# A change to a kernel

A Trainium2 kernel in raw Bass. Each change is traced through the code before it is run; then its result is given, and at the end why.

## The inputs

From the reference program:

~~~python
kernel_name = 'mk_vit_tower_d2_tok_img256_r4_e4b103'
~~~

The reference program's inputs, by name, type and shape:

~~~text
x: float32 [4, 3, 224, 224]
L0_tok_ln1_g: float32 [192]
L0_tok_ln1_b: float32 [192]
L0_tok_W1: float32 [192, 64]
L0_tok_b1: float32 [64]
L0_tok_ln2_g: float32 [64]
L0_tok_ln2_b: float32 [64]
L0_tok_Wp1: float32 [64, 64]
L0_tok_bp1: float32 [64]
L0_tok_lnp_g: float32 [64]
L0_tok_lnp_b: float32 [64]
L0_tok_Wp2: float32 [64, 64]
L0_tok_bp2: float32 [64]
L0_attn_wq: float32 [64, 64]
L0_attn_wk: float32 [64, 64]
L0_attn_wv: float32 [64, 64]
L0_attn_wa: float32 [64, 128]
L0_attn_wg: float32 [64, 64]
L0_attn_wo: float32 [64, 64]
L0_attn_gn_weight: float32 [64]
L0_attn_gn_bias: float32 [64]
L0_attn_bias: float32 [64]
L0_ffn_sW1: float32 [64, 64]
L0_ffn_sb1: float32 [64]
L0_ffn_sW2: float32 [64, 128]
L0_ffn_sb2: float32 [128]
L0_ffn_sW3: float32 [128, 64]
L0_ffn_sb3: float32 [64]
L0_ffn_eW1: float32 [4, 64, 128]
L0_ffn_eb1: float32 [4, 128]
L0_ffn_eW2: float32 [4, 128, 64]
L0_ffn_eb2: float32 [4, 64]
L0_ffn_eW3: float32 [4, 64, 64]
L0_ffn_eb3: float32 [4, 64]
L0_ffn_gW: float32 [64, 4]
L0_ffn_gb: float32 [4]
L1_attn_Q: float32 [8, 32, 64]
L1_attn_K: float32 [8, 32, 64]
L1_attn_VO: float32 [8, 64, 64]
L1_ffn_router_w: float32 [8, 64]
L1_ffn_w1: float32 [8, 64, 64]
L1_ffn_b1: float32 [8, 64]
L1_ffn_w2: float32 [8, 64, 64]
L1_ffn_b2: float32 [8, 64]
~~~

## The kernel

This version passes the check below. Parts that the changes do not touch are left out, as marked.

~~~python
from contextlib import ExitStack
import numpy as np
import concourse.bass as bass
from concourse import mybir
from concourse.alu_op_type import AluOpType as ALU
F32 = mybir.dt.float32
F32R = mybir.dt.float32r
ACT = mybir.ActivationFunctionType
AX = mybir.AxisListType
B, C, IMG, PS = 4, 3, 224, 8
NP = IMG // PS
TOK = NP * NP
HALF = TOK // 2
HCOL = NP // 2
D = 64
FEAT = C * PS * PS
KF = FEAT // 2
REP = 3
EPS = 1e-5
T = 112
NT = TOK // T
HEADS, R = 8, 32
HG = 4
NH = B * HEADS
LEAD = 14
BATCHES = ((0, 1), (2, 3), (4, 5), (6,))
HEAD_HALVES = 2 * NT
RING = 3
PTS = 4
E0, E1 = 4, 8
PAIRS = E1 // 2
GT = 98
NGT = HALF // GT
NQ = 2 * NGT
HROWS = 98
OJ, OC = 2, HCOL // 2
GROUPS = 7
class Tally:
    def __init__(self, start=0):
        self.n, self.reg = start, 0
    def one(self):
        self.n += 1
        return 1
    def now(self):
        return self.reg + self.n
    def next(self):
        return self.reg + self.n + 1
def repeat(engine, start, stop, per, body):
    before = {t: t.n for t in per}
    with engine.Fori(start, stop) as i:
        for t, k in per.items():
            t.reg = (i - start) * k if start else i * k
        body(i)
        for t, k in per.items():
            assert t.n - before[t] == k, (t.n - before[t], k)
    for t, k in per.items():
        t.n, t.reg = before[t] + k * (stop - start), 0
TABLE_A = [("ident", 128), ("w1_t", FEAT), ("c64", D), ("ln1_g", 2), ("ln1_b", 2), ("b1", 1),
# ... lines 59 to 66 left out
TABLE_B = [("ident", 128), ("center", 128), ("mean", 128), ("router", R), ("mw1", PAIRS * 128),
           ("mw2", PAIRS * D), ("mb2", 128), ("sel1", E1 * 128), ("idx1", E1), ("mb1", PAIRS)]
def columns(table):
    at, out = 0, {}
    for name, n in table:
        out[name] = (at, at + n)
        at += n
    return out, at
COLS_A, WIDTH_A = columns(TABLE_A)
EARLY_A = COLS_A["wp1_t"][0]
COLS_B, WIDTH_B = columns(TABLE_B)
def build(nc, x, table_a, table_b, out):
    ctx = ExitStack()
    with ctx:
        def sem(name):
            return ctx.enter_context(nc.semaphore(name))
        def sb(stack, name, shape, dt=F32):
            return stack.enter_context(nc.sbuf_tensor(name, shape, dt))
        wb = sb(ctx, "wb", [128, WIDTH_B])
        H = sb(ctx, "H", [128, B, HALF])
# ... lines 87 to 90 left out
        VB = sb(ctx, "VB", [128, HEADS, 2 * D + 2])
        XV = sb(ctx, "XV", [T, B, NT, D])
# ... lines 93 to 110 left out
        X = sb(patches, "X", [T, C, PS, IMG])
# ... lines 112 to 128 left out
        QKH = sb(reg1, "QKH", [128, 2, B * 2, TOK], F32R)
        QKL = sb(reg1, "QKL", [128, 2, B * 2, TOK], F32R)
        reg2 = ExitStack()
        wa = sb(reg2, "wa", [128, WIDTH_A])
        XF = sb(reg2, "XF", [D, B, TOK])
        sq = sb(reg2, "sq", [128, B, HALF])
# ... lines 135 to 139 left out
        PT = sb(reg2, "PT", [T, PTS, TOK])
        CT = sb(reg2, "CT", [128, HALF])
# ... lines 142 to 144 left out
        OUT = sb(reg2, "OUT", [GT, 2 * B, NQ * D])
# ... lines 146 to 157 left out
        HX = sb(reg1, "HX", [128, B, HALF])
        g1 = sb(reg1, "g1", [128, B, PAIRS, 2, HALF])
        Y = sb(reg1, "Y", [128, B, HALF])
        OT = sb(reg1, "OT", [OJ * NP, B, 2, OC * D])
        reg1.close()
        P = ctx.enter_context(nc.psum_tensor("P", [128, 8, 512], F32))
        def bank(n, w=HALF):
            return P[:, n, 0:w]
        def A(name, rows=128):
            lo, hi = COLS_A[name]
            return wa[0:rows, lo:hi]
        def Bt(name, rows=128):
            lo, hi = COLS_B[name]
            return wb[0:rows, lo:hi]
        def col(name, n=0, rows=128):
            lo = COLS_A[name][0] + n
            return wa[0:rows, lo:lo + 1]
        def square_buf(S):
            return sqm if S == 5 else sq
        def rstd_buf(S):
            return rsm if S == 5 else rs
# ... lines 179 to 186 left out
        w1_full, w1_ready, wp1_full, wp1_ready = sem("w1_full"), sem("w1_ready"), sem("wp1_full"), sem("wp1_ready")
# ... lines 188 to 215 left out
        QK_ORDER = ((0, 0), (1, 0), (0, 1), (1, 1))
        FIRST_RING = ((4, 5), (6, 7))
        LATER_RING = ((3, 4), (5, 6))
        XV_BANK = 7
        BETWEEN = {0: ("qk", 2, 0), 1: ("qk", 2, 1), 2: ("qk", 2, 2), 3: ("qk", 2, 3), 4: ("xv", 1), 5: ("qk", 3, 0),
                   6: ("qk", 3, 1), 7: ("qk", 3, 2), 9: ("qk", 3, 3), 10: ("xv", 2), 11: ("xv", 3)}
        SCORE_BANK, CTX_BANK, OUT_BANK = 3, 6, 7
        MOE1_BANKS = (7, 6)
        GATE_PAIRS = (4, 2)
        TANH_AT = 6
        OUT_PARTS = ((0, 4), (4, OC))
# ... lines 227 to 247 left out
        HID = hid_index()
        WBC_BANKS = (5, 6)
        def hidden_pair(m):
            return 2 * (m % 2) if m < 3 * PAIRS else 0
        def half_in_loop(s, u, c):
            return HEAD_HALVES * s + 2 * u + c
        def last_in_bank(j):
            return 2 if j < 2 else RING
        def block_bank(s):
            return half_in_loop(s, NT - 1, 0) % RING
        def wait_centred(engine, S, b):
            if S == TOK2:
                engine.wait_ge(t0_done, GROUPS)
            elif S == POOL3:
                engine.wait_ge(main_full, b + 1)
            else:
                engine.wait_ge(centred, 4 * (S - GATE) + b + 1)
        def bias_of(S):
            return biasc[:, S - POOL3:S - POOL3 + 1] if S in (POOL3, GATE, MOE0) else None
        def rows_bank(S, b):
            return bank(4 + b if S == MOE0 else b)
        def var_bank(S):
            return {TOK2: 3, MOE0: 0}.get(S, 4)
        def rstd_bank(S, b):
            return bank(4 + b if S == TOK2 else b) if S != MOE0 else rows_bank(S, b)
        def main_bank(S, b):
            return bank((4 if S == GATE else 0) + (b + 1) % B)
        LN, EXP, SILU = "natural_log", "exp_and_others", "silu_and_others"
        @block.sync
        def _(sync):
# ... lines 278 to 280 left out
            sync.wait_ge(pixels_in, 16 * B)
            sync.dma_start(wa[:, EARLY_A:WIDTH_A], table_a[:, EARLY_A:WIDTH_A]).then_inc(wb_in, 16)
            sync.dma_start(wb[:, :], table_b).then_inc(wb_in, 16)
            def features_in(b):
                sync.wait_ge(normed, 4 * ATT + b + 1)
                for h in range(2):
                    sync.dma_start(XF[:, b, h * HALF:(h + 1) * HALF],
                                   xhat[h * D:(h + 1) * D, b, :]).then_inc(xf_in[b], 16)
            def fill_stacks(i, s):
                rows = slice(s * R, (s + 1) * R)
                for dst, src in ((Qs[0:R, s, :], QKH[rows, 0, i, :]), (Qs[R:2 * R, s, :], QKH[rows, 0, i, :]),
                                 (Qs[2 * R:3 * R, s, :], QKL[rows, 0, i, :]),
                                 (Ks[0:R, s, :], QKH[rows, 1, i, :]), (Ks[R:2 * R, s, :], QKL[rows, 1, i, :]),
                                 (Ks[2 * R:3 * R, s, :], QKH[rows, 1, i, :])):
                    sync.dma_start(dst.bitcast(F32), src.bitcast(F32)).then_inc(slot_in[s], 16)
            def fill_values(b, group, s):
                sync.dma_start(XVs[:, s, :], XV[:, b, :, :].rearrange("p t d -> p (t d)")).then_inc(value_in[s], 16)
                sync.dma_start(VBs[:, s, :], VB[:, group * 4 + s, :]).then_inc(value_in[s], 16)
            def rows_to_stack(i, s):
                sync.wait_ge(turn_done, 4 * i + s + 1)
                for r in range(2):
                    sync.dma_start(Qs[96 + r:97 + r, s, :].bitcast(F32), mT[r * NT:(r + 1) * NT, :].bitcast(F32)).then_inc(mrow_in[s], 16)
# ... lines 303 to 317 left out
            def heads(i, b, group):
                for s in range(4):
                    sync.wait_ge(st_full, HEAD_HALVES * (4 * i + s + 1))
                    fill_stacks(i + 1, s)
                    rows_to_stack(i + (s >= 2), (s + 2) % 4)
                    sync.wait_ge(proj_full, 4 * i + s + 1)
                    fill_values(b, group, s)
            def image(b):
                heads(2 * b, b, 1)
                sync.wait_ge(qk_split, 8 * (B - 1))
                heads(2 * b + 1, b + 1, 0)
# ... lines 329 to 341 left out
        def _(scalar):
            scalar.dma_start(wa[:, 0:EARLY_A], table_a[:, 0:EARLY_A]).then_inc(wa_in, 16)
            steps = Tally()
            def deviations(g, p):
                scalar.wait_ge(stats_ready, g + 1)
                nc.scalar.activation(sd[:, p, :], mv[:, p, :, 1], ACT.Sqrt, bias=eps[0:T, :]).then_inc(sd_ready, 1)
            def turned_patches(g, p):
                scalar.wait_ge(turned, g + 1)
                for k in range(2):
                    nc.scalar.activation(xT[:, p, k, :], P[0:KF, 2 * p + k, 0:4 * T], ACT.Identity,
                                         bias=col("ln1_b", k, KF), scale=col("ln1_g", k, KF)).then_inc(xT_ready, 1)
            def tokens_out(g, p):
                scalar.wait_ge(patch_full, g + 1)
                nc.scalar.activation(
                    state.rearrange("p b (j i) -> p b j i", i=NP)[:, :, bass.ds(2 * g, 2), :].rearrange("p b j i -> p j b i"),
                    P[:, 4 + p, 0:2 * T].rearrange("p (j b i) -> p j b i", j=2, b=B), ACT.Identity,
                    bias=b1c[:, :]).then_inc(t0_done, 1)
# ... lines 359 to 364 left out
            def cycle(g, p):
                deviations(g + 1, 1 - p)
                turned_patches(g, p)
                tokens_out(g - 1, 1 - p)
            def two(i):
                cycle(2 * i + 1, 1)
                cycle(2 * i + 2, 0)
            repeat(scalar, 0, 2, {}, two)
            cycle(5, 1)
            turned_patches(6, 0)
            tokens_out(5, 1)
            tokens_out(6, 0)
            def norm(S):
                nc.scalar.preload_act_table_set(LN)
                for b in range(B):
                    wait_centred(scalar, S, b)
                    nc.scalar.activation(square_buf(S)[:, b, :], state[:, b, :] if S == TOK2 else rows_bank(S, b), ACT.Square,
                                         **({} if bias_of(S) is None else dict(bias=bias_of(S)))).then_inc(squared, 1)
                scalar.wait_ge(var_full, S + 1)
                nc.scalar.activation(rstd_buf(S)[:, :], bank(var_bank(S)), ACT.Ln, bias=eps[:, :]).then_inc(act_step, steps.one())
                nc.scalar.preload_act_table_set(EXP)
                scalar.wait_ge(act_step, steps.now())
                nc.scalar.activation(rstd_buf(S)[:, :], rstd_buf(S)[:, :], ACT.Exp, scale=-0.5).then_inc(rstd_ready, 1)
            norm(TOK2)
            norm(POOL3)
            nc.scalar.preload_act_table_set(SILU)
            for b in range(B):
                scalar.wait_ge(normed, 4 * POOL3 + b + 1)
                nc.scalar.activation(act[:, b, :], xhat[:, b, :], ACT.Silu, bias=col("lnp_b"), scale=col("lnp_g"))\
                  .then_inc(silu_ready, 1)
            norm(GATE)
            nc.scalar.preload_act_table_set(SILU)
            for b in range(B):
                scalar.wait_ge(main_full, 2 * B + b + 1)
                nc.scalar.activation(state[:, b, :], bank(b), ACT.Silu).then_inc(silu_ready, 1)
            norm(MOE0)
            for b in range(B):
                scalar.wait_ge(normed, 4 * MOE0 + b + 1)
                for h in range(2):
                    nc.scalar.activation(xs0[0:D, b, h * HALF:(h + 1) * HALF], xhat[h * D:(h + 1) * D, b, :], ACT.Copy)\
                      .then_inc(high_done, 1)
            def exponents(gate, n):
                src, dst = (gate.dif, gate.ex) if n == 0 else (gate.d21, gate.e21)
                nc.scalar.activation(dst, src, ACT.Exp).then_inc(expo_out, 1)
            def hidden(key, dst, func, bias=None, rows=128, width=HALF):
                k = HID[key]
                scalar.wait_ge(hid_full, k + 1)
                nc.scalar.activation(dst, P[0:rows, k % 4, 0:width], func, **({} if bias is None else dict(bias=bias)))\
                  .then_inc(hid_done, 1)
            for b in range(B + 1):
                if b >= 1:
                    c = b - 1
                    if c >= 1:
                        scalar.wait_ge(moe_full, c)
                    if c == 0:
                        scalar.wait_ge(expo_in, 2)
                        exponents(gate0, 1)
                    for p in range(E0 // 2):
                        for h in range(2):
                            hidden(("l2", c, p, h), h2[:, p, h, :], ACT.Relu, col("eb2", p))
                    for h in range(2):
                        hidden(("s2", c, h), s2[:, h, :], ACT.Relu, col("sb2"))
                    hidden(("wT", c), wT0[:, :], ACT.Copy, rows=96)
                if b < B:
                    hidden(("s1", b), s1[:, :], ACT.Relu, col("sb1"))
                    if b == 0:
                        hidden(("l1", 0, 0, 0), h1[:, 0, 0, :], ACT.Relu, col("eb1", 0))
                        scalar.wait_ge(expo_in, 1)
                        exponents(gate0, 0)
                    for e in range(E0):
                        for h in range(2):
                            if b or e or h:
                                hidden(("l1", b, e, h), h1[:, e, h, :], ACT.Relu, col("eb1", e))
            norm(ATT)
            def project_high(n):
                q, g = QK_ORDER[n]
                for h in range(2):
                    scalar.wait_ge(qk_full, 2 * n + h + 1)
                    nc.scalar.activation(QKH[:, q, g, h * HALF:(h + 1) * HALF], bank(FIRST_RING[n % 2][h]), ACT.Copy)\
                      .then_inc(qk_hi, 1)
            def project_raw(b, n):
                q, g = QK_ORDER[n]
                m = 4 * (b - 1) + n
                for h in range(2):
                    scalar.wait_ge(qk_full, 8 * b + 2 * n + h + 1)
                    nc.scalar.activation(QKL[:, q, 2 * b + g, h * HALF:(h + 1) * HALF].bitcast(F32),
                                         bank(LATER_RING[m % 2][h]), ACT.Copy).then_inc(qk_raw, 1)
            def values_out(b):
                scalar.wait_ge(xv_full, b + 1)
                nc.scalar.activation(XV[:, b, :, 0:D - 1],
                                     P[0:T, XV_BANK, 0:NT * D].rearrange("p (t d) -> p t d", d=D)[:, :, 0:D - 1],
                                     ACT.Copy).then_inc(xv_done, 1)
            for n in range(4):
                project_high(n)
            for n in range(4):
                project_raw(1, n)
            values_out(0)
            for kind, *at in BETWEEN.values():
                if kind == "qk":
                    project_raw(*at)
                else:
                    values_out(*at)
            def exp_half(n, s, u, c, first):
                k = HEAD_HALVES * n + 2 * u + c
                scalar.wait_ge(st_full, k + 1)
                if c == 0 and not (first and s == 0 and u < PTS):
                    scalar.wait_ge(av_done, NT * n + (u - 3 if u >= 4 else u - 6 if u == 3 else u - 2))
                nc.scalar.activation(PT[:, u % PTS, c * HALF:(c + 1) * HALF],
                                     P[0:T, SCORE_BANK + half_in_loop(s, u, c) % RING, 0:HALF],
                                     ACT.Exp, scale=float(D) ** -0.5).then_inc(exp_done, 1)
            def context_out(n, first):
                scalar.wait_ge(av_done, 7 * n + 7)
                if not first:
                    scalar.wait_ge(proj_full, n)
                nc.scalar.activation(CT[:, :], bank(6), ACT.Copy).then_inc(ctx_done, 1)
            def four_heads(i, first=False):
                for s in range(4):
                    n = 4 * i + s
                    for q, tiles in enumerate(BATCHES):
                        for u in tiles:
                            for c in range(2):
                                exp_half(n, s, u, c, first)
                        if q == 0 and not (first and s == 0):
                            context_out(n - 1, first and s == 1)
                        if q == 3 and s == 0 and not first:
                            group_out(i - 1)
            def group_out(i):
                scalar.wait_ge(sums, 3 * i + 3)
                nc.scalar.activation(OUT[:, i, :], acc[:, 0, :], ACT.Copy).then_inc(grouped, 1)
            four_heads(0, True)
            repeat(scalar, 1, 8, {}, four_heads)
            context_out(NH - 1, False)
            norm(MOE1)
            nc.scalar.preload_act_table_set("gelu_and_others")
            def gelu(m):
                scalar.wait_ge(pair_full, m + 1)
                n = hidden_pair(m)
                nc.scalar.activation(g1[:, m // PAIRS, m % PAIRS, :, :], P[:, n:n + 2, 0:HALF], ACT.Gelu,
                                     bias=Bt("mb1")[:, m % PAIRS:m % PAIRS + 1]).then_inc(pair_done, 1)
            for m in range(TANH_AT):
                gelu(m)
            scalar.wait_ge(expo_in, 3)
            nc.scalar.activation(gate1.e21, gate1.d21, ACT.Tanh, scale=-0.5).then_inc(expo_out, 1)
            for m in range(TANH_AT, B * PAIRS):
                gelu(m)
            def rows_out_of(b, part):
                c0, c1 = OUT_PARTS[part]
                scalar.wait_ge(out_full, 2 * b + part + 1)
                nc.scalar.activation(OT[:, b, :, :].rearrange("p h (c d) -> p h c d", d=D)[:, :, c0:c1, :],
                                     P[0:OJ * NP, part, 0:(c1 - c0) * 128].rearrange("p (c h d) -> p h c d", h=2, d=D),
                                     ACT.Copy).then_inc(out_done, 1)
            for b in range(B):
                for part in range(2):
                    rows_out_of(b, part)
        @block.gpsimd
        def _(pool):
            for b in range(1, B):
                for n, (q, g) in enumerate(QK_ORDER):
                    for h in range(2):
                        k = 8 * (b - 1) + 2 * n + h
                        cols = (slice(None), q, 2 * b + g, slice(h * HALF, (h + 1) * HALF))
                        pool.wait_ge(qk_raw, k + 1)
                        nc.gpsimd.tensor_copy(QKH[cols], QKL[cols].bitcast(F32)).then_inc(pool_hi, 1)
                        pool.wait_ge(pool_hi, k + 1)
                        nc.gpsimd.tensor_tensor(QKL[cols], QKL[cols].bitcast(F32), QKH[cols].bitcast(F32), ALU.subtract)\
                          .then_inc(qk_split, 1)
            def heads(i, first=False, final=False):
                for s, (dst, a, b_) in enumerate(((acc[:, 0, :], part[:, 0, :], part[:, 1, :]),
                                                  (acc[:, 1, :], acc[:, 0, :], part[:, 2, :]),
                                                  (acc[:, 0, :], acc[:, 1, :], part[:, 0, :]))[0:2 if final else 3], 1):
                    pool.wait_ge(proj_done, 4 * i + s + 1)
                    if s > 1:
                        pool.wait_ge(sums, 3 * i + s - 1)
                    elif not first:
                        pool.wait_ge(grouped, i)
                    nc.gpsimd.tensor_tensor(dst, a, b_, ALU.add).then_inc(sums, 1)
            heads(0, True)
            repeat(pool, 1, 2 * B - 1, {}, heads)
            heads(2 * B - 1, final=True)
            pool.wait_ge(join_full, 1)
            nc.gpsimd.memset(gate1.wsp[:, :, :].bitcast(F32), 0.0).then_inc(rows_cleared, 1)
            for b in range(B):
                pool.wait_ge(normed, 4 * MOE1 + b + 1)
                nc.gpsimd.tensor_tensor(HX[:, b, :], H[:, b, :], xhat[:, b, :], ALU.add).then_inc(base_ready, 1)
        @block.tensor
        def _(pe):
            def mm(dst, lhsT, rhs, start=True, stop=True, **more):
                return nc.tensor.matmul(dst, lhsT, rhs, start=start, stop=stop, **more)
            pe.wait_ge(wa_in, 16)
            w1_t = A("w1_t", D)
            for k in range(2):
                mm(P[0:KF, 7, k * D:(k + 1) * D], w1_t[:, k * KF:(k + 1) * KF], A("c64", D))
            for h in range(2):
                last = mm(P[h * D:(h + 1) * D, 7, FEAT:FEAT + 1], A("c64", D), A("b1", D))
            last.then_inc(w1_full, 1)
            def turn(g, p):
                pe.wait_ge(xn_ready, g + 1)
                for q in range(4):
                    for k in range(2):
                        last = nc.tensor.transpose(P[0:KF, 2 * p + k, q * T:(q + 1) * T], xn[:, p, q, k * KF:(k + 1) * KF],
                                                   A("ident", T)[:, 0:T])
                last.then_inc(turned, 1)
            def project(g, p):
                pe.wait_ge(xT_ready, 2 * g + 2)
                for k in range(2):
                    for h in range(2):
                        last = mm(P[h * D:(h + 1) * D, 4 + p, 0:2 * T], w1c[:, k, :], xT[:, p, k, 2 * T * h:2 * T * (h + 1)],
                                  k == 0, k == 1)
                last.then_inc(patch_full, 1)
            turn(0, 0)
            pe.wait_ge(w1_ready, 1)
            def two(i):
                turn(2 * i + 1, 1)
                project(2 * i, 0)
                turn(2 * i + 2, 0)
                project(2 * i + 1, 1)
            repeat(pe, 0, 3, {}, two)
            project(6, 0)
            def norm(S, source=None, count=None, meanwhile=None):
                if source is not None:
                    for b in range(B):
                        pe.wait_ge(source, count(b))
                        mm(bank(b), Bt("center"), H[:, b, :]).then_inc(centred, 1)
                for b in range(B):
                    pe.wait_ge(squared, B * S + b + 1)
                    last = mm(P[b * R:(b + 1) * R, var_bank(S), 0:HALF], means[:, :], square_buf(S)[:, b, :])
                last.then_inc(var_full, 1)
                if meanwhile is not None:
                    for b in range(B):
                        meanwhile(b)
                pe.wait_ge(rstd_ready, S + 1)
                for b in range(B):
                    if S != TOK2:
                        pe.wait_ge(copied, B * (S - POOL3) + b + 1)
                    rows = slice(b * R, (b + 1) * R)
                    mm(rstd_bank(S, b), spread[rows, :], rstd_buf(S)[rows, :]).then_inc(rstd_full, 1)
            pe.wait_ge(wb_in, 32)
            for h in range(2):
                last = mm(P[h * D:(h + 1) * D, 0, 0:HEADS * D], A("fold", D), A("vo", D))
            last.then_inc(vo_full, 1)
            mm(P[:, 1, 0:128], A("wp1_t"), Bt("center"))
            mm(P[:, 2, 0:128], A("wp2_t"), Bt("center"))
            mm(P[:, 2, 128:256], A("wo_t"), Bt("center"))
            for n, name in enumerate(("bp1", "bp2", "abias")):
                last = mm(P[:, 1, 128 + n:129 + n], Bt("center"), col(name))
            last.then_inc(wp1_full, 1)
            pe.wait_ge(means_set, 1)
            norm(TOK2)
            pe.wait_ge(vb_ready, 1)
            pe.wait_ge(wp1_ready, 1)
            pe.wait_ge(woy_ready, 1)
            for b in range(B):
                pe.wait_ge(normed, 4 * TOK2 + b + 1)
                mm(bank(b), wp1c[:, :], xhat[:, b, :]).then_inc(main_full, 1)
            norm(POOL3)
            for b in range(B):
                pe.wait_ge(silu_ready, b + 1)
                mm(bank(b), wp2c[:, :], act[:, b, :]).then_inc(centred, 1)
            def token_rows(b):
                if b == B - 1:
                    pe.wait_ge(act_step, GATE + 1)
                mm(main_bank(GATE, b), A("wp2"), act[:, b, :]).then_inc(main_full, 1)
            norm(GATE, meanwhile=token_rows)
            for b in range(B):
                pe.wait_ge(normed, 4 * GATE + b + 1)
                mm(bank(b), A("wg"), xhat[:, b, :]).then_inc(main_full, 1)
            pe.wait_ge(h0_ready, B)
            for b in range(B):
                mm(bank(4 + b), Bt("center"), H[:, b, :], True, False)
            for b in range(B):
                pe.wait_ge(silu_ready, B + b + 1)
                mm(bank(4 + b), woyc[:, :], state[:, b, :], False, True).then_inc(centred, 1)
            def gated_rows(b):
                if b == B - 1:
                    pe.wait_ge(act_step, MOE0 + 1)
                mm(main_bank(MOE0, b), woy[:, :], state[:, b, :]).then_inc(main_full, 1)
            norm(MOE0, meanwhile=gated_rows)
            def logits(weights, S):
                for b in range(B):
                    pe.wait_ge(normed, 4 * S + b + 1)
                    last = mm(P[b * R:(b + 1) * R, 4, 0:HALF], weights, xhat[:, b, :])
                last.then_inc(logits_full, 1)
            def turn_logits(gate, n):
                pe.wait_ge(logits_out, n)
                for ct in range(NGT):
                    last = nc.tensor.transpose(P[0:GT, 4, ct * 128:(ct + 1) * 128], gate.lt[:, ct * GT:(ct + 1) * GT], Bt("ident"))
                last.then_inc(logits_turned, 1)
            def bank_of(key, first):
                k = HID[key]
                n, size = k % 4, 4
                if k - size >= first:
                    pe.wait_ge(hid_done, k - size + 1)
                elif k < size:
                    pe.wait_ge(h_ready, B)
                return n
            def gate_rows(n, wsp, b, full):
                for ct in range(NGT):
                    last = nc.tensor.transpose(P[0:96, n, ct * GT:(ct + 1) * GT], wsp[:, ct * B + b, :].bitcast(F32),
                                               Bt("ident", GT)[:, 0:GT])
                last.then_inc(full, 1)
            ew2 = A("ew2").rearrange("p (e n) -> p e n", e=E0)
            ew3 = A("ew3").rearrange("p (e n) -> p e n", e=E0 // 2)
            sw2 = A("sw2").rearrange("p (h n) -> p h n", h=2)
            def first_layer(b):
                mm(bank(bank_of(("s1", b), 0)), A("sw1"), xhat[:, b, :]).then_inc(hid_full, 1)
                pe.wait_ge(split0, 2 * b + 2)
                if b == 0:
                    pe.wait_ge(w0_split, 1)
                for e in range(E0):
                    for h in range(2):
                        n = bank_of(("l1", b, e, h), 0)
                        for part in range(2):
                            last = mm(bank(n), ew1r[:, part, e, :], xs0[:, b, h * HALF:(h + 1) * HALF], part == 0, part == 1)
                        last.then_inc(hid_full, 1)
            def broadcast_gate(sel, rows, n):
                if n >= 2:
                    pe.wait_ge(wbc_done, n - 1)
                mm(bank(WBC_BANKS[n % 2]), sel, rows).then_inc(wbc_full, 1)
            logits(A("gw"), MOE0)
            turn_logits(gate0, 1)
            first_layer(0)
            for b in range(B):
                for p in range(E0 // 2):
                    pe.wait_ge(hid_done, HID["l1", b, 2 * p + 1, 1] + 1)
                    for h in range(2):
                        n = bank_of(("l2", b, p, h), 0)
                        for e in range(2):
                            last = mm(P[e * D:(e + 1) * D, n, 0:HALF], ew2[:, 2 * p + e, :], h1[:, 2 * p + e, h, :])
                        last.then_inc(hid_full, 1)
                pe.wait_ge(hid_done, HID["s1", b] + 1)
                for h in range(2):
                    mm(bank(bank_of(("s2", b, h), 0)), sw2[:, h, :], s1[:, :]).then_inc(hid_full, 1)
                if b == 0:
                    pe.wait_ge(gates_ready, 1)
                gate_rows(bank_of(("wT", b), 0), gate0.wsp, b, hid_full)
                if b + 1 < B:
                    first_layer(b + 1)
                pe.wait_ge(hid_done, HID["wT", b] + 1)
                if b == 0:
                    pe.wait_ge(sel0_ready, 1)
                for m in range(2):
                    broadcast_gate(sel0r[:, 0, m, :], wT0[:, :], E0 * b + m)
                if b >= 1:
                    pe.wait_ge(h_ready, B + b)
                for part in range(2):
                    mm(bank(7), eb3r[:, part, :], wT0[:, :], part == 0, False, skip_group_check=True)
                for h in range(2):
                    mm(P[h * D:(h + 1) * D, 7, 0:HALF], A("sw3"), s2[:, h, :], False, False, skip_group_check=True)
                for m in range(E0):
                    if m + 2 < E0:
                        broadcast_gate(sel0r[:, 1, m, :], wT0[:, :], E0 * b + m + 2)
                    pe.wait_ge(wbc_done, E0 * b + m + 1)
                    h = m % 2
                    last = mm(P[h * D:(h + 1) * D, 7, 0:HALF], ew3[:, m // 2, :], h2[:, m // 2, h, :], False,
                              m // 2 == E0 // 2 - 1, skip_group_check=True)
                last.then_inc(moe_full, 1)
            norm(ATT, h_ready, lambda b: B + b + 1)
            qk = A("qk").rearrange("p (q g h n) -> p q g h n", q=2, g=2, h=2)
            def project_pair(b, n):
                q, g = QK_ORDER[n]
                m = 4 * (b - 1) + n
                for h in range(2):
                    if b == 0:
                        banks = FIRST_RING[n % 2]
                        if n >= 2:
                            pe.wait_ge(qk_lo, 2 * (n - 2) + h + 1)
                    else:
                        banks = LATER_RING[m % 2]
                        if m >= 2:
                            pe.wait_ge(qk_raw, 2 * (m - 2) + h + 1)
                        else:
                            pe.wait_ge(qk_lo, 4 + 2 * m + h)
                    rows = slice(h * D, (h + 1) * D)
                    mm(bank(banks[h]), qk[rows, q, g, h, :], xhat[rows, b, :]).then_inc(qk_full, 1)
            def turn_values(b):
                pe.wait_ge(xf_in[b], 32)
                if b == 0:
                    pe.wait_ge(qk_lo, 8)
                else:
                    pe.wait_ge(xv_done, b)
                if b >= 2:
                    pe.wait_ge(turn_done, 1)
                for t in range(NT):
                    last = nc.tensor.transpose(P[0:T, XV_BANK, t * D:(t + 1) * D], XF[:, b, t * T:(t + 1) * T],
                                               Bt("ident", D)[:, 0:D])
                last.then_inc(xv_full, 1)
            pe.wait_ge(normed, 4 * ATT + 1)
            for n in range(4):
                project_pair(0, n)
            pe.wait_ge(normed, 4 * ATT + B)
            for n in range(4):
                project_pair(1, n)
            turn_values(0)
            pe.wait_ge(ones_set, 1)
            def max_half(i, s, t, c, bank_, back):
                half = HEAD_HALVES * (4 * i + s) + 2 * t + c
                if t == 0 and c == 0:
                    pe.wait_ge(slot_in[s], 96 * (i + 1))
                if back is not None:
                    pe.wait_ge(max_done, half - back + 1)
                mm(P[0:T, bank_, 0:HALF], Qs[0:96, s, t * T:(t + 1) * T], Ks[0:96, s, c * HALF:(c + 1) * HALF]).then_inc(max_full, 1)
            def max_turn(i, s):
                pe.wait_ge(mhl_ready, 4 * i + s + 1)
                nc.tensor.transpose(P[0:2 * NT, 7, 0:T], mhl[:, :].bitcast(F32), Bt("ident", T)[:, 0:T]).then_inc(turn_full, 1)
            def score_half(i, s, u, c, first):
                k = HEAD_HALVES * (4 * i + s) + 2 * u + c
                j = half_in_loop(s, u, c)
                if u == 0 and c == 0:
                    pe.wait_ge(mrow_in[s], 32 * (i + 1))
                if not (first and j < RING):
                    pe.wait_ge(exp_done, k - last_in_bank(j) + 1)
                mm(P[0:T, SCORE_BANK + j % RING, 0:HALF], Ks[:, s, u * T:(u + 1) * T],
                   Qs[:, s, c * HALF:(c + 1) * HALF]).then_inc(st_full, 1)
            def context_tile(i, s, u, first):
                n = 4 * i + s
                if u == 0:
                    pe.wait_ge(value_in[s], 32 * (i + 1))
                    if not first:
                        pe.wait_ge(ctx_done, n)
                pe.wait_ge(exp_done, HEAD_HALVES * n + 2 * u + 2)
                for h in range(2):
                    last = mm(P[h * D:(h + 1) * D, CTX_BANK, 0:HALF], XVs[:, s, u * D:(u + 1) * D], PT[:, u % PTS, h * HALF:(h + 1) * HALF],
                              u == 0, u == NT - 1, skip_group_check=True)
                last.then_inc(av_done, 1)
            def head_out(i, s, first, beside, bank_used):
# ... lines 790 to 795 left out
                W = D + 1
# ... lines 797 to 850 left out
            for b in range(B):
                pe.wait_ge(summed, b + 1)
                for k in range(NGT):
                    for h in range(2):
                        last = mm(P[h * D:(h + 1) * D, 2 + b, k * GT:(k + 1) * GT], OUT[:, 2 * b, (2 * k + h) * D:(2 * k + h + 1) * D],
                                  Bt("ident", GT)[:, 0:GT])
                last.then_inc(join_full, 1)
            norm(MOE1, h_ready, lambda b: 2 * B + b + 1)
            mw1 = Bt("mw1").rearrange("p (e n) -> p e n", e=PAIRS)
            mw2 = Bt("mw2").rearrange("p (e n) -> p e n", e=PAIRS)
            def hidden_layer(m):
                if m >= 2:
                    pe.wait_ge(pair_done, m - 1 if m <= 3 * PAIRS else m)
                for h in range(2):
                    rows = slice(h * D, (h + 1) * D)
                    last = mm(bank(hidden_pair(m) + h), mw1[rows, m % PAIRS, :], xhat[rows, m // PAIRS, :])
                last.then_inc(pair_full, 1)
# ... lines 868 to 880 left out
            def turn_out(b, part):
                if part == 0:
                    pe.wait_ge(h_ready, 3 * B + b + 1)
                if b == 0:
                    pe.wait_ge(pair_done, B * PAIRS)
                else:
                    pe.wait_ge(out_done, 2 * b + part - 1)
                c0, c1 = OUT_PARTS[part]
                for c in range(c0, c1):
                    w = OJ * NP
                    last = nc.tensor.transpose(P[0:w, part, (c - c0) * 128:(c - c0 + 1) * 128], Y[:, b, c * w:(c + 1) * w], Bt("ident"))
                last.then_inc(out_full, 1)
            logits(Bt("router"), MOE1)
# ... lines 894 to 929 left out
        def _(vector):
            steps = Tally()
            def own():
                vector.wait_ge(vec_step, steps.now())
# ... lines 934 to 938 left out
            def pixels(g, q):
                return X.rearrange("p c r w -> p (c r) w")[:, :, bass.ds((q // 2 * HCOL + 2 * g + q % 2) * PS, PS)]
            def stats(g, p):
                for q in range(4):
                    nc.vector.bn_stats(bst[:, p, q, :], pixels(g, q)).then_inc(vec_step, steps.one())
            def moments(g, p):
                for q in range(4):
                    last = nc.vector.bn_aggr(mv[:, p, q, :], bst[:, p, q, :])
                last.then_inc(stats_ready, 1)
            def apply(g, p):
                vector.wait_ge(sd_ready, g + 1)
                nc.vector.reciprocal(ri[:, p, :], sd[:, p, :]).then_inc(vec_step, steps.one())
                own()
                for q in range(4):
                    last = nc.vector.tensor_scalar(xn[:, p, q, :].rearrange("p (r w) -> p r w", w=PS), pixels(g, q),
                                                   mv[:, p, q, 0:1], ri[:, p, q:q + 1], ALU.subtract, ALU.mult)
                last.then_inc(xn_ready, 1)
# ... lines 956 to 965 left out
            def cycle(g, p):
                stats(g + 1, 1 - p)
                apply(g, p)
                moments(g + 1, 1 - p)
            def two(i):
                cycle(2 * i + 1, 1)
                cycle(2 * i + 2, 0)
# ... lines 973 to 975 left out
            def split_weights(hi, lo, w):
                nc.vector.tensor_copy(hi, w).then_inc(vec_step, steps.one())
                own()
                return nc.vector.tensor_tensor(lo, w, hi.bitcast(F32), ALU.subtract)
# ... lines 980 to 1000 left out
            def first_operands():
# ... lines 1002 to 1008 left out
                for h in range(2):
                    part_ = slice(h * D, (h + 1) * D)
                    at = h * (D + 1)
                    nc.vector.tensor_copy(VB[part_, :, at:at + D], P[part_, 0, 0:HEADS * D].rearrange("p (e d) -> p e d", d=D))
                    last = nc.vector.tensor_copy(VB[part_, :, at + D], wa[part_, COLS_A["e63"][0]:COLS_A["e63"][1]].broadcast_to([D, HEADS]))
                last.then_inc(vb_ready, 1)
                vector.wait_ge(wp1_full, 1)
# ... lines 1016 to 1029 left out
            def tokenizer_out():
                for b in range(B):
                    vector.wait_ge(main_full, B + b + 1)
                    nc.vector.tensor_scalar(H[:, b, :], main_bank(GATE, b), col("bp2"), None, ALU.add).then_inc(h0_ready, 1)
            def gate_out():
                vector.wait_ge(h0_ready, B)
                for b in range(B):
                    vector.wait_ge(main_full, 3 * B + b + 1)
                    nc.vector.scalar_tensor_tensor(H[:, b, :], main_bank(MOE0, b), col("abias"), H[:, b, :], ALU.add, ALU.add)\
                      .then_inc(h_ready, 1)
            norm(GATE, tokenizer_out)
            norm(MOE0, gate_out)
            def tt(o, a, b_, op):
                nc.vector.tensor_tensor(o, a, b_, op).then_inc(vec_step, steps.one())
                own()
            def reduce(o, a, op):
                nc.vector.tensor_reduce(o, a, AX.X, op).then_inc(vec_step, steps.one())
                own()
            def low_part(xs, split, b):
                for h in range(2):
                    vector.wait_ge(high_done, 2 * b + h + 1)
                    cols = slice(h * HALF, (h + 1) * HALF)
                    nc.vector.tensor_tensor(xs[D:128, b, cols], xhat[h * D:(h + 1) * D, b, :], xs[0:D, b, cols].bitcast(F32),
                                            ALU.subtract).then_inc(split, 1)
            def copy_logits(gate, n):
                vector.wait_ge(logits_full, n)
                nc.vector.tensor_copy(gate.lt[:, :], bank(4)).then_inc(logits_out, 1)
            def gating(gate, E, bias, idx, pair_softmax, asked, meanwhile):
                N = B * NGT * 2
                wide = [GT, N, E]
                def over(r):
                    return r.unsqueeze(2).broadcast_to(wide)
# ... lines 1062 to 1122 left out
            def times_gate(n, buf):
                vector.wait_ge(wbc_full, n + 1)
                nc.vector.tensor_tensor(buf, bank(WBC_BANKS[n % 2]), buf, ALU.mult).then_inc(wbc_done, 1)
# ... lines 1126 to 1138 left out
            def row_max(i, s, t, c, n):
                vector.wait_ge(max_full, HEAD_HALVES * (4 * i + s) + 2 * t + c + 1)
                nc.vector.tensor_reduce(mx[:, s % 2, c, t:t + 1], bank(n)[0:T, :], AX.X, ALU.max)\
                  .then_inc(max_done, 1)
            def minus_max(i, s, part_):
                if part_ == 0:
                    vector.wait_ge(max_done, 14 * (4 * i + s) + 14)
                    nc.vector.tensor_tensor(mxf[:, :], mx[:, s % 2, 0, :], mx[:, s % 2, 1, :], ALU.max).then_inc(vec_step, steps.one())
                elif part_ == 1:
                    own()
                    nc.vector.tensor_scalar(mhl[:, 0:NT], mxf[:, :], -1.0, None, ALU.mult).then_inc(vec_step, steps.one())
                else:
                    own()
                    nc.vector.scalar_tensor_tensor(mhl[:, NT:2 * NT], mxf[:, :], -1.0, mhl[:, 0:NT].bitcast(F32),
                                                   ALU.mult, ALU.subtract).then_inc(mhl_ready, 1)
            def max_rows(i, s):
                vector.wait_ge(turn_full, 4 * i + s + 1)
                nc.vector.tensor_copy(mT[:, :], P[0:2 * NT, 7, 0:T]).then_inc(turn_done, 1)
# ... lines 1157 to 1169 left out
            def divide(i, s):
                got = P[0:GT, 7, 0:(NQ - 1) * (D + 1)].rearrange("p (t d) -> p t d", d=D + 1)
                nc.vector.reciprocal(zi[:, 0:NQ - 1], got[:, :, D]).then_inc(vec_step, steps.one())
                own()
                nc.vector.tensor_tensor(part[:, s % 3, 0:(NQ - 1) * D].rearrange("p (t d) -> p t d", d=D), got[:, :, 0:D],
                                        zi[:, 0:NQ - 1].unsqueeze(2).broadcast_to([GT, NQ - 1, D]), ALU.mult).then_inc(proj_done, 1)
            def image_sum(b):
                vector.wait_ge(grouped, 2 * b + 2)
                nc.vector.tensor_tensor(OUT[:, 2 * b, :], OUT[:, 2 * b, :], OUT[:, 2 * b + 1, :], ALU.add).then_inc(summed, 1)
# ... lines 1179 to 1221 left out
            def operands():
                nc.vector.tensor_copy(sel1r[:, :, :, :], Bt("sel1", 96).rearrange("p (e h n) -> p e h n", e=PAIRS, h=2))\
                  .then_inc(sel1_ready, 1)
                split_weights(mb2r[:, 0, :], mb2r[:, 1, :], Bt("mb2", 96)).then_inc(sel1_ready, 1)
            norm(MOE1, operands)
            copy_logits(gate1, 2)
            def route():
                N, E = B * NGT * 2, E1
                gate, idx = gate1, Bt("idx1", GT).unsqueeze(1).broadcast_to([GT, N, E])
                def over(r):
                    return r[:, :].unsqueeze(2).broadcast_to([GT, N, E])
# ... lines 1233 to 1269 left out
            def block_sum(b):
                vector.wait_ge(moe_full, B + b + 1)
                vector.wait_ge(base_ready, b + 1)
                order = "p (j c i) -> p c j i"
                nc.vector.tensor_tensor(Y[:, b, :].rearrange("p (c j i) -> p c j i", c=OC, j=OJ),
                                        bank(MOE1_BANKS[b % 2]).rearrange(order, c=OC, j=OJ),
                                        HX[:, b, :].rearrange(order, c=OC, j=OJ), ALU.add).then_inc(h_ready, 1)
# ... lines 1277 to 1284 left out
class Gate:
    def __init__(self, tile, E):
        N = B * NGT * 2
        wide = {n: tile(f"gate{E}_{n}", [GT, N, E]) for n in ("a", "dif", "ex", "p", "s1", "s2")}
        flat = {n: tile(f"gate{E}_{n}", [GT, N]) for n in ("m", "v1", "v2", "d21", "e21")}
        self.a, self.p, self.s1, self.s2 = wide["a"], wide["p"], wide["s1"], wide["s2"]
        self.dif, self.ex = wide["dif"][:, :, :], wide["ex"][:, :, :]
        self.m, self.v1, self.v2 = flat["m"], flat["v1"], flat["v2"]
        self.d21, self.e21 = flat["d21"][:, :], flat["e21"][:, :]
        self.lt = tile(f"gate{E}_lt", [128, HALF])
        self.wsp = tile(f"gate{E}_wsp", [GT, B * NGT, 96], F32R)
def kernel(**inputs):
# ... lines 1297 to 1303 left out
    def table(cols, width, blocks):
        t = np.zeros((128, width), np.float32)
        for name, value in blocks.items():
            lo, hi = cols[name]
            t[0:value.shape[0], lo:hi] = value.reshape(value.shape[0], hi - lo)
        return t
    def diag(w):
        m = np.zeros((128, 2 * w.shape[1]), np.float32)
        m[0:D, 0:w.shape[1]] = w
        m[D:128, w.shape[1]:] = w
        return m
    def side(w):
        m = np.zeros((128, 2, w.shape[1]), np.float32)
        m[0:D, 0] = w
        m[D:128, 1] = w
        return m
    def padded(w):
        return np.concatenate([w, np.zeros((128, R - w.shape[1]), np.float32)], 1)
    def stacked(w):
        return np.concatenate([w, w])
    def pair_selectors(E):
        m = np.zeros((96, E // 2, 2, 128), np.float32)
        for p in range(E // 2):
            for h in range(2):
                for e in range(2):
                    for r in (0, 32):
                        m[r + h * E + 2 * p + e, p, h, e * D:(e + 1) * D] = 1
        return m
    def twice(v):
        return np.concatenate([v, v]).reshape(128, 1)
    def features(v):
        v = v.reshape(PS * PS, C, -1).transpose(1, 0, 2).reshape(2, KF, -1)
        return v.transpose(1, 0, 2)
    def gate_biases(v):
        E = v.shape[0]
        m = np.zeros((96, 128), np.float32)
        for h in range(2):
            for r in (0, 32):
                m[r + h * E:r + (h + 1) * E, h * D:(h + 1) * D] = v
        return m
# ... lines 1344 to 1350 left out
    qk = np.stack([np.stack([side(w[4 * g:4 * g + 4].reshape(4 * R, D).T) for g in range(2)], 1)
                   for w in (a["L1_attn_Q"], a["L1_attn_K"])], 1)
    common = {"ident": eye, "center": diag(np.eye(D, dtype=np.float32) - ones), "mean": diag(ones)}
    table_a = table(COLS_A, WIDTH_A, {"ident": eye,
        "w1_t": features(tok["W1"]).transpose(2, 1, 0), "c64": common["center"][0:D, 0:D], "wp1_t": diag(tok["Wp1"].T), "wp2_t": diag(tok["Wp2"].T), "wo_t": diag(gate["wo"].T), "wp2": diag(tok["Wp2"]),
# ... lines 1356 to 1359 left out
        "sel0": pair_selectors(E0), "gb": np.tile(moe0["gb"], (128, 2)),
        "idx0": np.tile(np.arange(E0, 0, -1, dtype=np.float32), (128, 1)),
# ... lines 1362 to 1368 left out
    table_b = table(COLS_B, WIDTH_B, common | {
        "router": padded(diag(moe1["router_w"].T)), "mw1": stacked(moe1["w1"].transpose(1, 0, 2)),
        "mw2": moe1["w2"].reshape(PAIRS, 128, D).transpose(1, 0, 2), "mb2": gate_biases(moe1["b2"]),
        "sel1": pair_selectors(E1), "idx1": np.tile(np.arange(E1, 0, -1, dtype=np.float32), (128, 1)),
# ... lines 1373 to 1375 left out
    aps = [nc.dram_tensor(n, v.shape, F32, kind="ExternalInput").ap() for n, v in arrays.items()]
    result = nc.dram_tensor("out", (B, REP * TOK, D), F32, kind="ExternalOutput").ap()
# ... lines 1378 to 1381 left out
~~~

## The check

Each version is built for the chip and then run in the instruction-level simulator with its race detector on. The run must end, and the outputs must be finite and agree with the reference within bounds. A version can fail by a data race, a semaphore race, a deadlock, NaN or inf, wrong values, a read of memory that it has not written, or a refusal by the build. The simulator fills memory that was never written with NaN and refuses most reads of bytes that still belong to an earlier tile.

## Change 1, to the kernel above

~~~diff
--- before.py
+++ after.py
@@ -571,6 +571,8 @@
                         last = mm(P[h * D:(h + 1) * D, 4 + p, 0:2 * T], w1c[:, k, :], xT[:, p, k, 2 * T * h:2 * T * (h + 1)],
                                   k == 0, k == 1)
                 last.then_inc(patch_full, 1)
+            for n in range(9):
+                mm(bank(6 + n % 2 if n else 6, 320), A("ident"), wa[:, 0:320])
             turn(0, 0)
             pe.wait_ge(w1_ready, 1)
             def two(i):
~~~

### Trace

1. The diff has one hunk, in the tensor block, after `project` is defined and before `turn(0, 0)`. It adds nine matmuls with stationary `A("ident")`, moving `wa[:, 0:320]`, and output `bank(6 + n % 2 if n else 6, 320)`. It adds no wait and no increment.

2. Operands. The conditional binds as `(6 + n % 2) if n else 6`. So n=0 gives bank 6, n=1 bank 7, n=2 bank 6, n=7 bank 7 and n=8 bank 6. Banks 6 and 7 exist among 8. A width of 320 fp32 is 1280 bytes, inside a 2 KiB bank. K is 128 and M is 128, and both operands are F32 in SBUF. That is legal for TensorE.

3. Are the read bytes of `wa` written? C=3 and PS=8 give FEAT = 192, KF = 96. `TABLE_A` starts with ident at 0:128, w1_t at 128:320 and c64 at 320:384. So `wa[:, 0:320]` is exactly ident and w1_t. `EARLY_A` is the start of "wp1_t"; the table's middle lines are left out, but the printed prefix already puts c64, ln1_g, ln1_b and b1 after column 320. The scalar DMA fills `wa[:, 0:EARLY_A]` on all 128 partitions and increments `wa_in` by 16, and PE passes `pe.wait_ge(wa_in, 16)` earlier. `table` starts from `np.zeros((128, width))`, so rows beyond D are zeros rather than unwritten bytes. The read is sound.

4. What is in banks 6 and 7 at that point? Just before, PE writes `P[0:KF, 7, k * D:(k + 1) * D]` for k=0,1: bank 7, partitions 0:96, columns 0:128. It then writes `P[h * D:(h + 1) * D, 7, FEAT:FEAT + 1]`: bank 7, partitions 0:128, column 192. The last of these does `then_inc(w1_full, 1)`. These are the centred W1 product and the centred bias. Bank 6 holds nothing yet.

5. Does bank 6 meet anyone? `turn` writes banks 0 to 3 and `project` writes 4 and 5. Later bank 6 writers are PE itself, and the Trainium skill states that matmuls start and complete in program order. Each new matmul is a start-and-stop write with nothing accumulating onto it. Bank 6 closes there.

6. Bank 7: is the product consumed before n=1 overwrites it? PE later reads `w1c[:, k, :]` in `project`, and scalar reads `b1c[:, :]` in `tokens_out`. Both are SBUF operands that must come out of PSUM through another engine, since the skill says TensorE cannot read PSUM and GpSimd and DMA have no PSUM access. The handshake is `w1_full` (PE increments) and `w1_ready`, on which PE waits before the loop of `project`. The copying lines themselves are in the left-out part, so their exact form is not shown; the only printed place where W1 is multiplied by c64 is bank 7, and the only signal for it is `w1_full`.

7. Order of PE instructions: three kinds of bank 7 write with `w1_full`, then n=0 into bank 6, n=1 into bank 7 columns 0:320, partitions 0:128, then n=3, 5, 7 likewise, then `turn(0, 0)` with `pe.wait_ge(xn_ready, g + 1)`, then `pe.wait_ge(w1_ready, 1)`. The first wait after the `w1_full` increment comes after all nine matmuls. The reader is released by `w1_full` reaching 1, and n=1 follows one matmul later with no wait on `w1_ready`. So nothing orders the four bank 7 overwrites against the reader's access to columns 0:128 and 192.

8. Could an earlier signal order them? PE's only earlier wait is `wa_in`, which comes before the product exists. A reader cannot have finished before `w1_full`, and no path goes from the reader back to PE before these matmuls. Every byte read, columns 0:128 on 96 partitions and column 192 on 128, lies inside the overwritten area.

9. Consequences if run on: depending on timing, the reader would get ident columns and w1_t values in place of the centred weights, giving finite wrong tokens. The skill also says that TensorE writing and another engine reading one bank and quadrant together raises `PSUM_COLLISION`.

10. Semaphores: the new matmuls neither wait nor increment, so no counts shift and no cycle forms. Values in the bank are finite.

11. Weighing: the unordered bank 7 write against the W1 reader is present on every schedule and is met at the kernel's start; wrong values are only a timing-dependent sequel that would show at the end. The forecast is a data race reported on PSUM bank 7.

Verdict before the run: it fails with a data race (chance of passing: 4 in 100).

### Result

The version failed with a data race.

~~~text
PsumBankConflict: PSUM bank conflict (core 0): DVE READ(P) and the earlier PE WRITE(P) both use PSUM bank 7, partitions 0-31, and nothing orders them: the earlier instruction is PE instruction #12 and engine DVE is only synchronized with PE instructions through #4.
Prior Instruction I-1631 :  PE Matmult out=[dt.float32@P_set+3584:[[4096, 128], [1, 320]]] in=[dt.float32@wa_set:[[4804, 128], [1, 320]], dt.float32@wa_set:[[4804, 128], [1, 128]]] start_tensor_calc=True stop_tensor_calc=True tile_size=(128, 128) tile_position=(0, 0) 
Current Instruction I-3907 : DVE TensorCopy wait:S[w1_full]>=1 out=[dt.float32@w1c_set:[[128, 96], [1, 128]]] in=[dt.float32@P_set+3584:[[4096, 96], [1, 128]]] 
~~~

## Trying a fix

Step 7 found it. PE #12, I-1631, is n=7's 320-column write at P+3584, bank 7. DVE copy I-3907 into `w1c` waits only for `w1_full`, PE #4. This repair keeps bank 7 untouched until `w1_ready`; bank 5 needs no new wait.

~~~diff
--- before.py
+++ after.py
@@ -573,5 +573,5 @@
                 last.then_inc(patch_full, 1)
             for n in range(9):
-                mm(bank(6 + n % 2 if n else 6, 320), A("ident"), wa[:, 0:320])
+                mm(bank(6 - n % 2, 320), A("ident"), wa[:, 0:320])
             turn(0, 0)
             pe.wait_ge(w1_ready, 1)
~~~

All nine matmuls remain, alternating between banks 6 and 5, so bank 7 keeps the products for DVE. Bank 5 is next written by `project(1, 1)` on PE itself, with a fresh start, and scalar reads it only after `patch_full` reaches 2. No count and no allocation changes. The remaining risk is an early access to bank 5 or 6 in a left-out line, which is unlikely because nothing printed puts data there before these matmuls. Chance of passing: 95 in 100.

The patched version passed the check.

The run confirms that no race remains with the nine matmuls on banks 6 and 5; the patched version was not run on a chip. The patch cures the fault and adds no wait. It keeps all nine and the alternation, and gives up only the use of bank 7. That the left-out lines touch neither bank early was a guess, which the passing check supports.

## Why change 1 failed

The deciding rule is the check's ordering by bank and partitions: another engine's read must be ordered with every PE write to the same bank in the same group of 32 partitions. The PSUM page of the Trainium skill agrees, and adds that colliding readers mostly get wrong data; a chip could also hand DVE overwritten weights (not run). Before the change, PE wrote bank 7 no further between the `w1_full` increment and `pe.wait_ge(w1_ready, 1)`.

The trace in hindsight. The forecast was right. Steps 7 and 8 decided it, and both hold in that no wait separates the four bank 7 overwrites from the reader.

Step 7 is false in "three kinds of bank 7 write with `w1_full`": the code has two kinds, the product loop and the bias loop, four matmuls in all, with the increment only on the fourth.

Step 6 rested on the left-out copying lines, inferring a reader released by `w1_full`; the message confirms it as a DVE TensorCopy into `w1c`. The patched version still writes bank 6 for even n, which bears out step 5, and its pass shows no second fault.

To carry over. When matmuls are added between a PSUM result's completion increment and the wait for its consumer, list the bank and the partitions of every trip, and check that none writes the bank, in the same group of 32 partitions, that another engine has just been released to copy.
